# A change to a kernel

A Trainium2 kernel in raw Bass. Each change is traced through the code before it is run; then its result is given, and at the end why.

## The inputs

The reference program's inputs, by name, type and shape:

~~~text
L0_attn_x: float32 [2, 512, 256]
L0_attn_Wq: float32 [2048, 256]
L0_attn_Wk: float32 [2048, 256]
L0_attn_Wv: float32 [2048, 256]
L0_attn_Wo: float32 [256, 2048]
L0_ffn_router_w: float32 [32, 256]
L0_ffn_gate_w: float32 [32, 96, 256]
L0_ffn_up_w: float32 [32, 96, 256]
L0_ffn_down_w: float32 [32, 256, 96]
L1_attn_w_norm: float32 [256]
L1_attn_W_in: float32 [256, 1024]
L1_attn_conv_w: float32 [4, 512]
L1_attn_conv_b: float32 [512]
L1_attn_W_xp: float32 [512, 160]
L1_attn_W_dt: float32 [128, 512]
L1_attn_b_dt: float32 [512]
L1_attn_A_log: float32 [512, 16]
L1_attn_D: float32 [512]
L1_attn_W_out: float32 [512, 256]
L1_ffn_gate_cp: float32 [2033]
L1_ffn_up_cp: float32 [2033]
L1_ffn_down_cp: float32 [2033]
L2_attn_nu_log: float32 [32]
L2_attn_theta_log: float32 [32]
L2_attn_B_re: float32 [32, 256]
L2_attn_B_im: float32 [32, 256]
L2_attn_C_re: float32 [256, 32]
L2_attn_C_im: float32 [256, 32]
L2_attn_D: float32 [256]
L2_ffn_lut: float32 [16]
L2_ffn_gate_idx: int32 [688, 256]
L2_ffn_up_idx: int32 [688, 256]
L2_ffn_down_idx: int32 [256, 688]
L3_attn_w_q: float32 [256, 2048]
L3_attn_b_q: float32 [2048]
L3_attn_w_k: float32 [256, 2048]
L3_attn_b_k: float32 [2048]
L3_attn_w_v: float32 [256, 2048]
L3_attn_b_v: float32 [2048]
L3_attn_w_o: float32 [2048, 256]
L3_attn_b_o: float32 [256]
L3_ffn_router_scale: float32 [256]
L3_ffn_gate_w: float32 [256, 8]
L3_ffn_gate_up: float32 [8, 256, 512]
L3_ffn_down: float32 [8, 256, 256]
L3_ffn_per_expert_scale: float32 [8]
~~~

## The kernel

This version passes the check below. Parts that the changes do not touch are left out, as marked.

~~~python
from contextlib import ExitStack
import numpy as np
import concourse.bass as bass
from concourse import mybir
FP32 = mybir.dt.float32
FP32R = mybir.dt.float32r
BF16 = mybir.dt.bfloat16
INT32 = mybir.dt.int32
ACT = mybir.ActivationFunctionType
ALU = mybir.AluOpType
AXIS = mybir.AxisListType
P = 128
BATCH, T, D = 2, 512, 256
# ... lines 14 to 18 left out
QK_SCALE = float(HD) ** -0.5
# ... lines 20 to 22 left out
GROUPS = 8
F0 = E0 * I0 // GROUPS
F3 = E3 * I3 // GROUPS
CH, NS, RANK, TAPS = 512, 16, 128, 4
KC = CH // P
# ... lines 28 to 40 left out
        self.sem = ctx.enter_context(nc.semaphore(name))
        self.base = 0
    def at(self, n):
        return self.base + n
# ... lines 45 to 54 left out
    def all(self, instruction):
        self.link(instruction)
        self.wait()
class Machine:
    def __init__(self, nc, ctx, dram):
        self.nc, self.ctx, self.dram = nc, ctx, dram
        self.signals = {}
        sb = lambda name, shape, dt=FP32: ctx.enter_context(nc.sbuf_tensor(name, shape, dt))
# ... lines 63 to 83 left out
        self.banks = ctx.enter_context(nc.psum_tensor("banks", [P, 6, 512], FP32))
    def hold_parts(self, stage_ctx):
        sb = self.local(stage_ctx)
        self.xnT_parts_of[1] = [sb(f"xnT_{part}1", [P, KD, T], FP32R) for part in ("high", "low")]
    def hold_projection(self, stage_ctx):
        sb = self.local(stage_ctx)
# ... lines 90 to 96 left out
    def sig(self, name):
        if name not in self.signals:
            self.signals[name] = Signal(self.nc, self.ctx, name)
        return self.signals[name]
# ... lines 101 to 150 left out
def transition(m, ctx):
    nc, dram = m.nc, m.dram
    sb = m.local(ctx)
# ... lines 154 to 172 left out
    def scalar(act):
        act.wait_ge(loaded.sem, loaded.at(16 * len(constants)))
        chain = Chain(act, act_chain)
# ... lines 176 to 183 left out
        nc.scalar.activation(lru[:, 7:8], lru[:, 6:7], ACT.Exp, scale=-1.0).then_inc(lru_act.sem, 1)
# ... lines 185 to 191 left out
        chain = Chain(dve, lru_chain)
# ... lines 193 to 220 left out
def powers(m, ctx):
    nc, lru = m.nc, m.lru
    sb = m.local(ctx)
# ... lines 224 to 226 left out
    def gpsimd(pool):
        chain = Chain(pool, lru_chain)
        multiply = lambda out, a, b: nc.gpsimd.tensor_tensor(out, a, b, ALU.mult)
# ... lines 230 to 252 left out
        sb = m.local(ctx)
        self.m = m
        self.rows = sb("spline_rows", [P, 8, 3, D])
        self.loaded, self.chain = m.sig("points_loaded"), m.sig("pool_chain")
# ... lines 257 to 269 left out
        chain = Chain(pool, self.chain)
# ... lines 271 to 294 left out
class RowsBeside:
    def __init__(self, spline, bank):
        self.m, self.rows, self.bank = spline.m, spline.rows, bank
        self.turned, self.stored = self.m.sig("rows_turned"), self.m.sig("turned_stored")
    def tensor(self, pe, n, half):
        nc, m = self.m.nc, self.m
        if n or half:
            pe.wait_ge(self.stored.sem, self.stored.at(2 * n + half))
# ... lines 303 to 308 left out
    def scalar(self, act, n, half):
# ... lines 310 to 312 left out
        if half:
            src = m.banks[:, self.bank, 0:2 * P].rearrange("p (k c) -> p k c", k=KD)
            nc.scalar.activation(m.spline_down[:, 2 * q:2 * q + 2, side * P:(side + 1) * P], src, ACT.Copy)\
              .then_inc(self.stored.sem, 1)
# ... lines 317 to 322 left out
        last.then_inc(self.stored.sem, 1)
# ... lines 324 to 326 left out
class TableWeights:
    LINKS = 4 + 4 + 4
    def __init__(self, m, sb, first, lent=None):
        self.m, self.at = m, first
# ... lines 331 to 339 left out
        self.loaded, self.chain = m.sig("table_loaded"), m.sig("table_chain")
# ... lines 341 to 345 left out
    def start(self, sp):
        sp.dma_start(self.table[:], self.m.dram["lut"].broadcast_to([P, LUT])).then_inc(self.loaded.sem, 16)
# ... lines 348 to 351 left out
    def part(self, dve, g, par, pair, quarter):
        nc, chain = self.m.nc, Chain(dve, self.chain, self.LINKS * g)
        carry = lambda n: nc.vector.memset(self.carrier[:, n:n + 1], 0.0)
        chain.n = (0, 4, 4, 8)[quarter]
# ... lines 356 to 360 left out
        if quarter == 1:
            chain.wait()
            dve.sem_inc(self.read.sem, 1)
            dve.sem_inc(self.bits_ready.sem, 1)
# ... lines 365 to 404 left out
class Norm:
    def __init__(self, m, b, layer, banks, xn_free=None):
        self.m, self.b, self.layer, self.banks, self.xn_free = m, b, layer, banks, xn_free
        self.x, self.xnT, self.parts, self.rms = m.x_of[b], m.xnT_of[b], m.xnT_parts_of[b], m.rms_of[b]
        self.split = layer != 1
# ... lines 410 to 417 left out
        self.chain = None
    def stats(self, dve):
        m, nc = self.m, self.m.nc
        self.chain = chain = Chain(dve, self.ln_chain)
# ... lines 422 to 443 left out
    def scale(self, dve):
        m, nc, chain = self.m, self.m.nc, self.chain
# ... lines 446 to 467 left out
    def store(self, act, k):
        nc, bank = self.m.nc, self.m.banks[:, self.banks[k], :]
# ... lines 470 to 479 left out
    def add_input(self, pool):
        pool.wait_ge(self.normed.sem, self.normed.at(NT))
        self.m.nc.gpsimd.tensor_tensor(self.x[:], self.x[:], self.m.xn[:], ALU.add).then_inc(self.added.sem, 1)
# ... lines 483 to 570 left out
        sb = self.sb = m.local(ctx)
# ... lines 572 to 592 left out
def attention(m, layer, ctx, spline=None, ahead=None, buffers=None, norm_here=False):
# ... lines 594 to 612 left out
    sb, QK, VALUES = buffers.sb, buffers.QK, buffers.VALUES
# ... lines 614 to 633 left out
        b, at = SCORE_AT[i]
# ... lines 635 to 637 left out
    def turned_tile(k, of=None):
# ... lines 639 to 643 left out
    def high_qk(act, par, use):
        act.wait_ge(loaded[par].sem, loaded[par].at(16 * use))
        nc.scalar.activation(parts[par][0][:, 0:QK], raw[par][:, 0:QK], ACT.Copy).then_inc(qk_split_high.sem, 1)
    def high_values(act, par, use):
        act.wait_ge(values_loaded[par].sem, values_loaded[par].at(16 * use))
        nc.scalar.activation(values_parts[par][0][:], raw_values[par][:], ACT.Copy).then_inc(values_high.sem, 1)
# ... lines 650 to 676 left out
    def first_scalar(act):
        high_qk(act, 0, 1)
        high_values(act, 0, 1)
        nc.scalar.activation(parts[0][0][:, QK:], raw[0][:, QK:], ACT.Copy).then_inc(wo_high.sem, 1)
# ... lines 681 to 701 left out
    def tensor(pe):
# ... lines 703 to 801 left out
        pe.sem_inc(added.sem, 1)
# ... lines 803 to 828 left out
    def vector(dve):
# ... lines 830 to 845 left out
        def turn_rest(h, chain):
# ... lines 847 to 851 left out
            nc.vector.tensor_tensor(qkT[0:64], rot[:], qk_psum[0:64], ALU.add).then_inc(qk_ready.sem, 1)
# ... lines 853 to 858 left out
        def softmax(h, chain, next_turned=False):
# ... lines 860 to 925 left out
    def scalar(act):
        def spread_rest(h):
            if rotary:
                act.wait_ge(qk_projected.sem, qk_projected.at(2 * h + 2))
                nc.scalar.activation(qkT[64:P], qk_psum[64:P], ACT.Copy).then_inc(qk_rest_ready.sem, 1)
# ... lines 931 to 935 left out
        def store_v(n, half, par):
            act.wait_ge(v_projected.sem, v_projected.at(n + 1))
            out = v[par][:, 2 * half:2 * half + 2].rearrange("p t c -> p (t c)")
            nc.scalar.activation(out, v_psum, ACT.Copy).then_inc(v_ready.sem, 1)
        def exponentials(h):
            act.wait_ge(max_ready.sem, max_ready.at(h + 1))
            for i in (3, 2, 1, 0):
                last = nc.scalar.activation(prob_tile(i), score_tile(i), ACT.Exp, bias=neg_max[:, i:i + 1],
                                            scale=QK_SCALE, accum_out=row_sum[:, i:i + 1])
# ... lines 945 to 950 left out
        def store_y(h):
            act.wait_ge(attended.sem, attended.at(h + 1))
            if rotary:
                nc.scalar.activation(yT[:], v_psum, ACT.Copy, scale=1.0 / 3.0).then_inc(y_ready.sem, 1)
            else:
                nc.scalar.activation(yT[:], v_psum, ACT.Identity, bias=bias_of(h, 2)).then_inc(y_ready.sem, 1)
        def high_wo(h, par):
            act.wait_ge(added.sem, added.at(h))
            nc.scalar.activation(parts[par][0][:, QK:], raw[par][:, QK:], ACT.Copy).then_inc(wo_high.sem, 1)
# ... lines 960 to 1037 left out
        self.multiply, self.turn, self.add, self.activate = multiply, turn, add, activate
        self.store_turned, self.store_low, self.gate, self.close = store_turned, store_low, gate, close
        self.act_out, self.hidden = act_out, hidden
def gated_mlp_engines(m, shape, sb, first_bank, gate_up, down, scale_of, split, turned_banks=2, lent=None):
    nc = m.nc
    gate_done, gated, hidden_ready = m.sig("gate_up_done"), m.sig("gated"), m.sig("hidden_ready")
    hidden_turned, hiddenT_ready, added = m.sig("hidden_turned"), m.sig("hiddenT_ready"), m.sig("group_added")
    F, R = shape.cols, len(shape.rows)
    if lent is None:
        act_out = [sb(f"act_out{i}", [P, F])[:] for i in range(2)]
        hidden = [sb(f"hidden{i}", [P, F])[:] for i in range(2)]
        hiddenT = [sb(f"hiddenT{i}", [P, R, P], FP32R if split else FP32)[:] for i in range(2)]
        hiddenT_low = [sb(f"hiddenT_low{i}", [P, R, P], FP32R)[:] for i in range(2)] if split else None
    else:
        act_out, hidden, hiddenT, hiddenT_low = lent
# ... lines 1053 to 1062 left out
    def multiply(t, par, gpar):
        gate, up, both = gate_up_psum(par)
        if split:
            outs = [both] if both is not None else [gate, up]
            for w, out in enumerate(outs):
                for k in range(KD):
                    left = [part[:, k, t * P:(t + 1) * P] for part in m.xnT_parts]
                    right = [part if both is not None else part[:, w] for part in gate_up(gpar, k)]
                    last = exact_product(nc, out, left, right, k == 0, k == KD - 1)
            last.then_inc(gate_done.sem, 1)
            return
        if both is not None:
            for k in range(KD):
                last = nc.tensor.matmul(both, m.xnT[:, k, t * P:(t + 1) * P], gate_up(gpar, k),
                                        start=k == 0, stop=k == KD - 1)
        else:
            for w, out in enumerate((gate, up)):
                for k in range(KD):
                    last = nc.tensor.matmul(out, m.xnT[:, k, t * P:(t + 1) * P], gate_up(gpar, k)[:, w],
                                            start=k == 0, stop=k == KD - 1)
        last.then_inc(gate_done.sem, 1)
    def turn(pe, n, par, bank=None):
        bank = par if bank is None else bank
        pe.wait_ge(hidden_ready.sem, hidden_ready.at(n + 1))
# ... lines 1087 to 1092 left out
    def add(pe, n, t, par, gpar):
        pe.wait_ge(hiddenT_ready.sem, hiddenT_ready.at(n + 1))
        if split:
            pe.wait_ge(low_ready.sem, low_ready.at(n + 1))
            for r, rows in enumerate(shape.rows):
                left = [hiddenT[par][0:rows, r], hiddenT_low[par][0:rows, r]]
                last = exact_product(nc, m.acc_tile(t), left, [part[0:rows] for part in down(gpar, r)],
                                     False, False, skip_group_check=True)
            last.then_inc(added.sem, 1)
            return
        for r, rows in enumerate(shape.rows):
            last = nc.tensor.matmul(m.acc_tile(t), hiddenT[par][0:rows, r], down(gpar, r)[0:rows],
                                    start=False, stop=False, skip_group_check=True)
        last.then_inc(added.sem, 1)
    def activate(act, n, par):
        act.wait_ge(gate_done.sem, gate_done.at(n + 1))
        nc.scalar.activation(act_out[par], gate_up_psum(par)[0], shape.act).then_inc(gated.sem, 1)
    def store_turned(act, n, par, bank=None):
        bank = par if bank is None else bank
# ... lines 1112 to 1125 left out
    def gate(dve, n, g, t, par):
# ... lines 1127 to 1136 left out
        last.then_inc(hidden_ready.sem, 1)
# ... lines 1138 to 1148 left out
def mixture(m, layer, ctx, table_at=None, buffers=None, rows=None, norm=None):
# ... lines 1150 to 1152 left out
    F, R = shape.cols, len(shape.rows)
# ... lines 1154 to 1160 left out
    ITEMS = NT * GROUPS
# ... lines 1162 to 1166 left out
    sb = m.local(ctx)
# ... lines 1168 to 1184 left out
    multiply, turn, add = mlp.multiply, mlp.turn, mlp.add
# ... lines 1186 to 1194 left out
    def load_router(sp):
        sp.dma_start(router[:], router_dram).then_inc(loaded.sem, 16)
        if layer == 3:
            sp.dma_start(router_scale[:], m.dram["router_scale"]).then_inc(loaded.sem, 16)
            sp.dma_start(per_expert[:], m.dram["per_expert"].broadcast_to([P, E])).then_inc(loaded.sem, 16)
# ... lines 1200 to 1229 left out
    def tensor(pe):
        pe.sem_inc(added.sem, 1)
# ... lines 1232 to 1266 left out
        chain = Chain(dve, dve_chain)
# ... lines 1268 to 1276 left out
        chain = chains[0]
# ... lines 1278 to 1295 left out
    def vector(dve):
# ... lines 1297 to 1299 left out
        chain = chains[0]
# ... lines 1301 to 1330 left out
        for n in range(ITEMS - TAIL, ITEMS):
# ... lines 1332 to 1335 left out
    def high_gu(act, g, gpar, use):
        act.wait_ge(experts_loaded[gpar].sem, experts_loaded[gpar].at(use))
        nc.scalar.activation(parts[gpar][0][:, 0:GU], raw[gpar][:, 0:GU], ACT.Copy)\
          .then_inc(gu_high.sem, 1)
    def high_down(act, g, gpar):
        if not (isinstance(g, int) and g < 2):
            act.wait_ge(added.sem, added.at(NT * (g - 1) + 1))
        nc.scalar.activation(parts[gpar][0][:, GU:], raw[gpar][:, GU:], ACT.Copy)\
# ... lines 1344 to 1349 left out
    def scalar(act):
        def step_act(n, c, pair, final=False):
            if not (final and n == ITEMS - 1):
# ... lines 1353 to 1380 left out
        for n in range(ITEMS - TAIL, ITEMS):
            step_act(n, n % UNROLL, n // UNROLL, final=n >= ITEMS - UNROLL)
        if norm:
            norm.scalar(act, norm.phases - 1)
    def gpsimd(pool):
        def low(columns, high, split, g, gpar):
            pool.wait_ge(high.sem, high.at(g + 1))
            nc.gpsimd.tensor_tensor(parts[gpar][1][:, columns], raw[gpar][:, columns],
                                    parts[gpar][0][:, columns].bitcast(FP32), ALU.subtract)\
              .then_inc(split.sem, 1)
# ... lines 1391 to 1422 left out
    return Stage(close, sync, tensor, vector, scalar, gpsimd), ahead, (added, ITEMS + 1)
def state_space(m, b, ctx, norm, load_in):
# ... lines 1425 to 1431 left out
    dt_done, dt_taken, softplus_step, logged = (m.sig("dt_done"), m.sig("dt_taken"), m.sig("softplus_step"),
                                                m.sig("softplus_logged"))
# ... lines 1434 to 1439 stand in the diff
                                             m.sig("z_gated"))
    y_taken, gated_y, joined = m.sig("y_taken"), m.sig("gated_y"), m.sig("joined")
    multiplied, bent, hidden_ready = m.sig("gate_up_done"), m.sig("gated"), m.sig("hidden_ready")
    dve_chain = m.sig("dve_chain")
    DECAYS, INFLOWS, PRODUCTS = 2, 4, 3
# ... lines 1445 to 1465 stand in the diff
        NORM_VECTOR[48] = norm.scale_again
# ... lines 1467 to 1473 left out
    sb = m.local(ctx)
    u, silu_z = sb("u", [P, KC, T]), sb("silu_z", [P, KC, T])
    delta, du = sb("delta", [P, KC, T]), sb("du", [P, KC, T])
    Bs, Cs = sb("Bs", [P, NS, T]), sb("Cs", [P, NS, T])
    rings = sb("rings", [P, INFLOWS + PRODUCTS, T])
    inflow, product = rings[:, 0:INFLOWS], rings[:, INFLOWS:]
    state = sb("state", [P, 3, T])
# ... lines 1481 to 1502 stand in the diff
        sp.dma_start(w_xp, dram["w_xp"]).then_inc(xp_loaded.sem, 16)
# ... lines 1504 to 1506 left out
    def tensor(pe):
        def project(out, column, done):
            for k in range(KD):
                last = nc.tensor.matmul(out, m.w_in[:, k, column * P:(column + 1) * P], m.xmT[k],
                                        start=k == 0, stop=k == KD - 1)
# ... lines 1512 to 1541 stand in the diff
                for k in range(KD):
                    last = nc.tensor.matmul(out, m.spline_gu[:, k, w, f * P:(f + 1) * P], m.xnT[:, k, half],
                                            start=k == 0, stop=k == KD - 1)
            last.then_inc(multiplied.sem, 1)
        def add(i):
            pe.wait_ge(hidden_ready.sem, hidden_ready.at(i + 1))
            for t in range(2):
                nc.tensor.matmul(m.acc_tile(i % 2 * 2 + t), hidden[i % 2][:, t * P:(t + 1) * P],
                                 m.spline_down[:, i // 2], start=False, stop=False, skip_group_check=True)
        def join(c):
            if c == 0:
                pe.wait_ge(out_loaded.sem, out_loaded.at(16))
            pe.wait_ge(gated_y.sem, gated_y.at(c + 1))
            for t in range(NT):
# ... lines 1556 to 1561 stand in the diff
            project(x_psum(c), c, x_projected)
        clear_acc(m, pe)
        pe.wait_ge(xp_loaded.sem, xp_loaded.at(16))
        for k in range(KC):
            pe.wait_ge(u_ready.sem, u_ready.at(k + 1))
            last = to_bc(k)
            if k == KC - 1:
# ... lines 1569 to 1571 left out
        pe.wait_ge(loaded.sem, loaded.at(16 * len(loads)))
        pe.wait_ge(dt_in.sem, dt_in.at(1))
# ... lines 1574 to 1587 stand in the diff
                pe.wait_ge(y_taken.sem, y_taken.at(c - 1))
# ... lines 1589 to 1606 stand in the diff
                pe.wait_ge(z_taken.sem, z_taken.at(KC))
# ... lines 1608 to 1613 stand in the diff
        def take_x(c):
            act.wait_ge(x_projected.sem, x_projected.at(c + 1))
            nc.scalar.activation(conv[:, c], x_psum(c), ACT.Identity, scale=vec[:, c, TAPS - 1:TAPS],
                                 bias=vec[:, c, 4:5]).then_inc(first_tap.sem, 1)
# ... lines 1618 to 1624 stand in the diff
        def relu_dt(c):
            nc.scalar.activation(delta[:, c], dt_psum(c), ACT.Relu, bias=vec[:, c, 5:6]).then_inc(dt_taken.sem, 1)
        def exp_dt(c, step):
            act.wait_ge(softplus_step.sem, softplus_step.at(step))
            nc.scalar.activation(du[:, c], du[:, c], ACT.Exp, scale=-1.0).then_inc(softplus_step.sem, 1)
        def ln_dt(c, step):
            act.wait_ge(softplus_step.sem, softplus_step.at(step))
            nc.scalar.activation(du[:, c], du[:, c], ACT.Ln, bias=1.0).then_inc(logged.sem, 1)
# ... lines 1633 to 1641 left out
        nc.scalar.preload_act_table_set("natural_log_exp_and_others")
        act.wait_ge(loaded.sem, loaded.at(16 * len(loads)))
# ... lines 1644 to 1654 stand in the diff
                act.wait_ge(delta_ready.sem, delta_ready.at(c + 1))
            act.wait_ge(scanned.sem, scanned.at(step + 1))
            if step == 1:
                act.wait_ge(dt_taken.sem, dt_taken.at(1))
            nc.scalar.activation(decay_psum(step), delta[:, c], ACT.Exp, scale=A[:, c, n:n + 1])\
              .then_inc(decay_ready.sem, 1)
# ... lines 1661 to 1671 stand in the diff
                relu_dt(RELU_AT[step])
            if step in EXP_AT:
                exp_dt(EXP_AT[step], 6)
            if step in LN_AT:
                ln_dt(LN_AT[step], 5 + LN_AT[step])
            if step == TABLE_AT:
                nc.scalar.preload_act_table_set("exp_and_others")
            if step in Z_BEND:
                z = Z_BEND[step]
                act.wait_ge(z_projected.sem, z_projected.at(z + 1))
                if z < 2:
                    nc.scalar.activation(silu_z[:, z], z_psum, ACT.Tanh, scale=0.5).then_inc(z_bent.sem, 1)
                else:
                    nc.scalar.activation(silu_z[:, z], z_psum, ACT.Copy).then_inc(z_taken.sem, 1)
# ... lines 1686 to 1691 left out
        for c in (2, 3):
            act.wait_ge(z_taken.sem, z_taken.at(KC))
            nc.scalar.activation(silu_z[:, c], silu_z[:, c], ACT.Silu).then_inc(z_gated.sem, 1)
    def vector(dve):
        chain = Chain(dve, dve_chain)
        dve.wait_ge(vec_loaded.sem, vec_loaded.at(16))
        for c in range(KC):
            dve.wait_ge(first_tap.sem, first_tap.at(c + 1))
            for j in range(TAPS - 2, -1, -1):
                back = TAPS - 1 - j
                last = nc.vector.scalar_tensor_tensor(conv[:, c, back:], x_psum(c)[:, 0:T - back], vec[:, c, j:j + 1],
                                                      conv[:, c, back:], ALU.mult, ALU.add)
# ... lines 1704 to 1706 left out
        dve.wait_ge(a_ready.sem, a_ready.at(1))
        chain.link(nc.vector.tensor_scalar(A[:], A[:], -1.0, None, ALU.mult))
        dve.wait_ge(bc_done.sem, bc_done.at(1))
        chain.all(nc.vector.tensor_copy(split[0:2 * NS], bc_psum))
        chain.all(nc.vector.tensor_tensor(rest, bc_psum, split[0:2 * NS], ALU.subtract))
        chain.all(nc.vector.tensor_copy(mid, rest))
        chain.link(nc.vector.tensor_copy(split[2 * NS:4 * NS], mid))
        nc.vector.tensor_tensor(split[4 * NS:6 * NS], rest, mid, ALU.subtract).then_inc(bc_split.sem, 1)
# ... lines 1715 to 1739 stand in the diff
            nc.vector.tensor_tensor_scan(state[:, step % 3], decay_psum(step), inflow[:, step % INFLOWS],
                                         0.0, ALU.mult, ALU.add).then_inc(scanned.sem, 1)
        def take_y(c):
            dve.wait_ge(summed.sem, summed.at(2 * NS * (c // 2 + 1) - 1 + c % 2 + PRODUCTS))
            nc.vector.scalar_tensor_tensor(u[:, c], u[:, c], vec[:, c, 6:7], y_psum(c), ALU.mult, ALU.add)\
              .then_inc(y_taken.sem, 1)
        def gate_z(c):
            dve.wait_ge(z_bent.sem, z_bent.at(c + 1))
            nc.vector.scalar_tensor_tensor(silu_z[:, c], silu_z[:, c], 1.0, z_psum, ALU.add, ALU.mult)\
# ... lines 1749 to 1759 left out
        for step in range(STEPS):
            c, n = channel_of(step), state_of(step)
            if step + 1 < STEPS:
                scan(step + 1)
# ... lines 1764 to 1780 stand in the diff
                gate_y(Y_GATE[step])
            if step in NORM_VECTOR:
# ... lines 1783 to 1785 left out
        for c in (2, 3):
            take_y(c)
# ... lines 1788 to 1806 stand in the diff
                pool.wait_ge(dt_taken.sem, dt_taken.at(2))
                nc.gpsimd.tensor_tensor(delta[:, late], delta[:, late], du[:, late], ALU.add)\
                  .then_inc(delta_ready.sem, 1)
            if step in DELTA_TIMES:
                late = DELTA_TIMES[step]
                pool.wait_ge(delta_ready.sem, delta_ready.at(late + 1))
                nc.gpsimd.tensor_tensor(du[:, late], delta[:, late], u[:, late], ALU.mult)\
# ... lines 1814 to 1819 stand in the diff
            in_loaded.close(16)
# ... lines 1821 to 1828 stand in the diff
                     (hidden_ready, ITEMS)):
            s.close(n)
    return Stage(close, sync, tensor, vector, scalar, gpsimd), (joined, KC)
def clear_acc(m, pe):
    for h in range(2):
        m.nc.tensor.matmul(m.acc[:, h, :], m.ident_bf[0:1], m.mask_bf[0:1, 0:1].broadcast_to([1, T]), start=True,
                           stop=False, skip_group_check=True)
def linear_recurrence(m, b, ctx, parts, norm, split_here):
# ... lines 1837 to 1839 left out
    ITEMS = 2 * NT
    N2 = 2 * STATES
    STEPS = 9
    sb = m.local(ctx)
# ... lines 1844 to 1855 left out
    multiply, turn, add = mlp.multiply, mlp.turn, mlp.add
    activate, store_turned, gate = mlp.activate, mlp.store_turned, mlp.gate
    store_low = mlp.store_low
    lru_psum = m.banks[0:N2, 4 + 1, :]
    NORM_AT = {0: (0,), 1: (1,), 4: (2,), 5: (3, 4), 6: (5,), 7: (6, 7)}
    norm_phases = lambda n: NORM_AT.get(n, ())
    def sync(sp):
        sp.dma_start(w_b[:], dram["lru_b"]).then_inc(loaded.sem, 16)
        sp.dma_start(w_c[:], dram["lru_c"]).then_inc(loaded.sem, 16)
        sp.dma_start(skip[:], dram["lru_d"].broadcast_to([P, D])).then_inc(skip_loaded.sem, 16)
    def tensor(pe):
# ... lines 1867 to 1879 left out
        multiply(0, 0, 0)
        for n in range(ITEMS):
            if n < NT:
                double(2 * n + 1)
            if n + 1 < ITEMS:
                if n + 1 == NT and split_here:
                    pe.wait_ge(piece_split.sem, piece_split.at(3))
                multiply((n + 1) % NT, (n + 1) % 2, (n + 1) // NT)
# ... lines 1888 to 1892 left out
            if n:
                add(pe, n - 1, (n - 1) % NT, (n - 1) % 2, (n - 1) // NT)
            for phase in norm_phases(n):
                norm.tensor(pe, phase)
        pe.wait_ge(h_ready.sem, h_ready.at(STEPS + 1))
# ... lines 1898 to 1900 left out
        add(pe, ITEMS - 1, NT - 1, 1, 1)
    def vector(dve):
# ... lines 1903 to 1906 left out
        def double(s):
# ... lines 1908 to 1910 left out
            nc.vector.tensor_tensor(h[:, shift:], h[:, shift:], lru_psum[:, shift:], ALU.add)\
# ... lines 1912 to 1914 left out
        for n in range(ITEMS):
# ... lines 1916 to 1918 left out
            if n + 1 < ITEMS:
# ... lines 1920 to 1923 left out
    def scalar(act):
        def high(piece):
            at = slice(*pieces[piece])
            nc.scalar.activation(parts[0][:, at], m.lut_w[:, at], ACT.Copy).then_inc(piece_high.sem, 1)
# ... lines 1928 to 1938 left out
    def gpsimd(pool):
# ... lines 1940 to 1948 left out
        nc.gpsimd.tensor_tensor(m.x_of[b][:], m.x_of[b][:], extra[:], ALU.add).then_inc(skip_step.sem, 1)
# ... lines 1950 to 1961 left out
def join(m, b, done, also=None, out=None):
    nc, x = m.nc, m.x_of[b]
    joined, stored = m.sig("sequence_joined"), m.sig("sequence_stored")
    def vector(dve):
# ... lines 1966 to 1968 left out
        for h in range(2):
            x_pair = x[:, 2 * h:2 * h + 2].rearrange("p t d -> p (t d)")
            nc.vector.tensor_tensor(x_pair, x_pair, m.acc[:, h, :], ALU.add).then_inc(joined.sem, 1)
    def sync(sp):
        for h in range(2):
            sp.wait_ge(joined.sem, joined.at(h + 1))
            sp.dma_start(out[b, h * 2 * P:(h + 1) * 2 * P].rearrange("(t p) d -> p t d", p=P),
                         x[:, 2 * h:2 * h + 2]).then_inc(stored.sem, 16)
    return Stage(lambda: joined.close(2), sync=sync if out is not None else None, vector=vector)
def wait_stored(m):
    stored = m.sig("sequence_stored")
    def sync(sp):
        sp.wait_ge(stored.sem, stored.at(BATCH * 32))
# ... lines 1982 to 1994 left out
def hybrid_stack_kernel(nc, dram, out):
    with ExitStack() as ctx:
        m = Machine(nc, ctx, dram)
        with ExitStack() as projection_ctx:
# ... lines 1999 to 2016 left out
            for b in range(BATCH):
                with ExitStack() as layer_ctx:
                    m.turn_to(b)
                    z_projected = m.sig("ss_z_projected")
                    norm = Norm(m, 1 - b, 1 + b, (2, 2), (z_projected.sem, z_projected.at(KC)))
# ... lines 2022 to 2040 left out
def shape_constants():
# ... lines 2042 to 2050 left out
    rows = np.arange(6 * NS)[:, None] % (2 * NS) == np.arange(2 * NS)[None, :]
    out["ones"] = np.ones((1, P), f32)
    out["select"] = rows.astype(bf16)
# ... lines 2054 to 2057 left out
    base, frac, at = spline_grid()
# ... lines 2059 to 2074 left out
    at = i - 1 - base[:, None]
# ... lines 2076 to 2080 left out
def by_rows(w, rows=P):
    return np.ascontiguousarray(w.reshape(-1, rows, w.shape[-1]).transpose(1, 0, 2))
def laid_out(v):
# ... lines 2084 to 2106 left out
    out["router0"] = by_rows(v["L0_ffn_router_w"].T)
# ... lines 2108 to 2110 left out
    out["router3"] = by_rows(v["L3_ffn_gate_w"])
    out["experts3"] = experts(gate_up(gu[:, :, 0].reshape(D, -1), gu[:, :, 1].reshape(D, -1)),
                              down(v["L3_ffn_down"].reshape(E3 * I3, D)))
    out["router_scale"] = np.ascontiguousarray(v["L3_ffn_router_scale"].reshape(KD, P).T)
# ... lines 2115 to 2121 stand in the diff
                          v["L1_attn_D"][None]])
    out["ss_vec"] = np.ascontiguousarray(vec.reshape(7, KC, P).transpose(2, 1, 0))
    out["a_log"] = by_rows(v["L1_attn_A_log"])
# ... lines 2125 to 2129 left out
    out["lru_b"] = by_rows(np.concatenate([v["L2_attn_B_re"], v["L2_attn_B_im"]]).T)
# ... lines 2131 to 2141 left out
def kernel(**inputs):
    import concourse.bacc as bacc
    from concourse.bass_utils import run_bass_kernel_spmd
    arrays = laid_out({name: np.asarray(a) for name, a in inputs.items()})
    arrays.update(shape_constants())
    arrays = {f"in_{name}": np.ascontiguousarray(a) for name, a in arrays.items()}
    nc = bacc.Bacc("TRN2", target_bir_lowering=False, num_devices=1)
    dram = {name[3:]: nc.dram_tensor(name, a.shape, mybir.dt.from_np(a.dtype), kind="ExternalInput").ap()
            for name, a in arrays.items()}
# ... lines 2151 to 2154 left out
~~~

## The check

Each version is built for the chip and then run in the instruction-level simulator with its race detector on. The run must end, and the outputs must be finite and agree with the reference within bounds. A version can fail by a data race, a semaphore race, a deadlock, NaN or inf, wrong values, a read of memory that it has not written, or a refusal by the build. The simulator fills memory that was never written with NaN and refuses most reads of bytes that still belong to an earlier tile.

## Change 1, to the kernel above

~~~diff
--- before.py
+++ after.py
@@ -1434,6 +1434,7 @@
     a_ready, delta_ready, du_ready = m.sig("a_ready"), m.sig("delta_ready"), m.sig("du_ready")
     first_spread, first_stored = m.sig("first_spread"), m.sig("first_stored")
     spread, stored = m.sig("bc_spread"), m.sig("bc_stored")
+    own_inflow, half_taken, up_taken = m.sig("own_inflow"), m.sig("half_gate_taken"), m.sig("up_taken")
     inflow_ready, decay_ready, scanned = m.sig("inflow_ready"), m.sig("decay_ready"), m.sig("scanned")
     product_ready, summed = m.sig("product_ready"), m.sig("summed")
     z_projected, z_bent, z_taken, z_gated = (m.sig("ss_z_projected"), m.sig("z_bent"), m.sig("z_taken"),
@@ -1445,21 +1446,26 @@
     STEPS = KC * NS
     channel_of = lambda step: 2 * (step // (2 * NS)) + step % 2
     state_of = lambda step: step // 2 % NS
-    SPREADS, FIRST, LEAD = 2 * NS, 3, 6
+    ROWS = [("B", 0), ("B", 1)] + [row for n in range(NS - 2) for row in (("C", n), ("B", n + 2))] + \
+           [("C", NS - 2), ("C", NS - 1)]
+    NROWS = len(ROWS)
+    place = {row: r for r, row in enumerate(ROWS)}
+    LEAD = 4
     HALF = T // 2
     ITEMS = INTER1 // P * 2
-    GATE_AT = {7 + i * 54 // (ITEMS - 1): i for i in range(ITEMS)}
-    ADD_AT = {step + 1: i for step, i in GATE_AT.items()}
+    GATE_AT = {9 + i * 52 // (ITEMS - 1): i for i in range(ITEMS)}
+    ADD_AT = {step + 3: i for step, i in GATE_AT.items()}
     TANH_AT = {step + 2: i for step, i in GATE_AT.items()}
-    MULTIPLY_FIRST = 3
-    ABS_AT, RELU_AT = {0: 3, 2: 2}, {0: 3, 3: 2}
-    EXP_AT, LN_AT, TABLE_AT = {4: 2, 5: 3}, {6: 2, 7: 3}, 8
-    DELTA_ADD, DELTA_TIMES = {10: 2, 18: 3}, {14: 2, 22: 3}
+    FINISH_AT = {step + 5: i for step, i in GATE_AT.items()}
+    MULTIPLY_FIRST = 4
+    ABS_AT, RELU_AT = {0: 3, 4: 2}, {0: 3, 5: 2}
+    EXP_AT, LN_AT, TABLE_AT = {6: 2, 7: 3}, {8: 2, 9: 3}, 10
+    DELTA_ADD, DELTA_TIMES = {12: 2, 20: 3}, {16: 2, 24: 3}
     Z_AT = {28: 0, 31: 1, 35: 2, 38: 3}
     Z_BEND = {31: 0, 34: 1, 38: 2, 41: 3}
     Z_GATE = {30: 0, 33: 1}
     Y_GATE = {35: 0, 36: 1}
-    JOIN_AT = {37: 0, 41: 1}
+    JOIN_AT = {40: 0, 42: 1}
     NORM_VECTOR = {37: norm.stats, 42: norm.scale}
     NORM_ROOT = 40
     if norm.with_xm:
@@ -1481,22 +1487,22 @@
     w_out = sb("w_out", [P, KC, D])
     vec, A = sb("vec", [P, KC, 7]), sb("A", [P, KC, NS])
     select, split = sb("select", [6 * NS, 2 * NS], BF16), sb("bc_parts", [6 * NS, T], BF16)
-    act_out, hidden = sb("act_out", [P, HALF]), [sb(f"hidden{i}", [P, HALF]) for i in range(2)]
+    hidden, half_gate = [sb(f"hidden{i}", [P, HALF]) for i in range(2)], sb("half_gate", [P, HALF])
     rank_in, w_dt = Bs[:, NS - 2], Bs[:, NS - 1]
     w_xp = product.rearrange("p a t -> p (a t)")[:, 0:KC * (RANK + 2 * NS)].rearrange("p (k c) -> p k c", k=KC)
     rest, mid = state[0:2 * NS, 1], state[0:2 * NS, 2].bitcast(BF16)[:, 0:T]
     conv = delta
     bank = lambda i: m.banks[:, i, :]
     x_psum = lambda c: bank((4, 5, 2, 3)[c])
-    rank_psum, bc_psum = bank(0), m.banks[0:2 * NS, 1, :]
+    rank_psum, wide_psum, bc_psum = bank(0), bank(1), m.banks[0:2 * NS, 1, :]
     dt_psum = lambda c: bank((4, 5, 0, 3)[c])
-    first_psum = lambda j: bank(2 - j % 2)
     decay_psum = lambda step: bank(1 + 2 * (step % DECAYS))
     y_psum = lambda c: bank(4 + c % 2)
     gate_psum, up_psum = m.banks[:, 0, 0:HALF], m.banks[:, 0, HALF:]
-    spread_psum, z_psum = bank(2), bank(2)
-    row_of = lambda j: (j % 2) * NS + j // 2
-    home_of = lambda j: (Cs if j % 2 else Bs)[:, j // 2]
+    z_psum = bank(2)
+    row_of = lambda r: (NS if ROWS[r][0] == "C" else 0) + ROWS[r][1]
+    home_of = lambda r: (Cs if ROWS[r][0] == "C" else Bs)[:, ROWS[r][1]]
+    row_psum = lambda r: bank(1 if r == 1 else 2)
     loads = [(w_dt, dram["w_dt"]), (A[:], dram["a_log"]), (select[:], dram["select"])]
     def sync(sp):
         sp.dma_start(vec[:], dram["ss_vec"]).then_inc(vec_loaded.sem, 16)
@@ -1512,30 +1518,25 @@
             last.then_inc(done.sem, 1)
         def project_z(c):
             if c == 0:
-                pe.wait_ge(stored.sem, stored.at(SPREADS - FIRST))
+                pe.wait_ge(stored.sem, stored.at(NROWS - 1))
             else:
                 pe.wait_ge(z_taken.sem, z_taken.at(c))
             project(z_psum, KC + c, z_projected)
         def to_rank(k):
-            return nc.tensor.matmul(rank_psum, w_xp[:, k, 0:RANK], u[:, k], start=k == 0, stop=k == KC - 1)
+            return nc.tensor.matmul(rank_psum, w_xp[:, k, 2 * NS:], u[:, k], start=k == 0, stop=k == KC - 1)
         def to_bc(k):
-            return nc.tensor.matmul(bc_psum, w_xp[:, k, RANK:], u[:, k], start=k == 0, stop=k == KC - 1)
+            return nc.tensor.matmul(wide_psum, w_xp[:, k, 0:P], u[:, k], start=k == 0, stop=k == KC - 1)
         def to_dt(c):
             nc.tensor.matmul(dt_psum(c), w_dt[:, c * P:(c + 1) * P], rank_in, start=True, stop=True)\
               .then_inc(dt_done.sem, 1)
-        def spread_row(j, out):
-            r = row_of(j)
-            return nc.tensor.matmul(out, select[:, r:r + 1].broadcast_to([6 * NS, P]), split[:], start=True, stop=True)
-        def spread_first(j):
-            if j >= 2:
-                pe.wait_ge(first_stored.sem, first_stored.at(j - 1))
-            spread_row(j, first_psum(j)).then_inc(first_spread.sem, 1)
-        def spread_next(j):
-            if j == FIRST:
-                pe.wait_ge(first_stored.sem, first_stored.at(FIRST))
-            else:
-                pe.wait_ge(stored.sem, stored.at(j - FIRST))
-            spread_row(j, spread_psum).then_inc(spread.sem, 1)
+        def spread_row(r):
+            if r == 2:
+                pe.wait_ge(first_stored.sem, first_stored.at(1))
+            elif r > 2:
+                pe.wait_ge(stored.sem, stored.at(r - 1))
+            of = row_of(r)
+            nc.tensor.matmul(row_psum(r), select[:, of:of + 1].broadcast_to([6 * NS, P]), split[:],
+                             start=True, stop=True).then_inc((first_spread if r == 0 else spread).sem, 1)
         def multiply(i):
             f, half = i // 2, slice(i % 2 * HALF, (i % 2 + 1) * HALF)
             for w, out in enumerate((gate_psum, up_psum)):
@@ -1556,6 +1557,7 @@
                 last = nc.tensor.matmul(m.acc_tile(t), u[:, c, t * P:(t + 1) * P], w_out[:, c],
                                         start=False, stop=False, skip_group_check=True)
             last.then_inc(joined.sem, 1)
+        pe.sem_inc(summed.sem, PRODUCTS)
         if load_in:
             pe.wait_ge(in_loaded.sem, in_loaded.at(16))
         for c in range(KC):
@@ -1574,14 +1576,12 @@
         to_dt(0)
         to_dt(1)
         pe.wait_ge(bc_split.sem, bc_split.at(1))
-        spread_first(0)
-        spread_first(1)
+        spread_row(0)
+        spread_row(1)
         to_dt(2)
         to_dt(3)
-        spread_first(2)
-        for j in range(FIRST, LEAD):
-            spread_next(j)
-        pe.sem_inc(summed.sem, PRODUCTS)
+        for r in range(2, LEAD + 1):
+            spread_row(r)
         for step in range(STEPS):
             c, n = channel_of(step), state_of(step)
             if c >= 2 and n == 0:
@@ -1589,18 +1589,19 @@
             pe.wait_ge(product_ready.sem, product_ready.at(step + 1))
             nc.tensor.matmul(y_psum(c), m.ident[:], product[:, step % PRODUCTS], start=n == 0, stop=n == NS - 1)\
               .then_inc(summed.sem, 1)
-            if step + LEAD < SPREADS:
-                spread_next(step + LEAD)
+            if step + LEAD + 1 < NROWS:
+                spread_row(step + LEAD + 1)
             if step in JOIN_AT:
                 join(JOIN_AT[step])
             if step == MULTIPLY_FIRST:
                 pe.wait_ge(dt_taken.sem, dt_taken.at(2))
                 multiply(0)
             if step in ADD_AT:
-                item = ADD_AT[step]
-                add(item)
-                if item + 1 < ITEMS:
-                    multiply(item + 1)
+                add(ADD_AT[step])
+            if GATE_AT.get(step, ITEMS) + 1 < ITEMS:
+                item = GATE_AT[step] + 1
+                pe.wait_ge(up_taken.sem, up_taken.at(item))
+                multiply(item)
             if step in Z_AT:
                 project_z(Z_AT[step])
             if step in NORM_TURN:
@@ -1608,6 +1609,7 @@
                 norm.turn(pe, NORM_TURN[step])
             if step in XM_TURN:
                 norm.turn_again(pe, XM_TURN[step])
+        add(ITEMS - 1)
         join(2)
         join(3)
     def scalar(act):
@@ -1618,7 +1620,6 @@
         def silu_u(c):
             act.wait_ge(conv_ready.sem, conv_ready.at(c + 1))
             nc.scalar.activation(u[:, c], conv[:, c], ACT.Silu).then_inc(u_ready.sem, 1)
-        steps = [0]
         def abs_dt(c):
             act.wait_ge(dt_done.sem, dt_done.at(c + 1))
             nc.scalar.activation(du[:, c], dt_psum(c), ACT.Abs, bias=vec[:, c, 5:6]).then_inc(softplus_step.sem, 1)
@@ -1644,11 +1645,15 @@
         nc.scalar.activation(A[:], A[:], ACT.Exp).then_inc(a_ready.sem, 1)
         act.wait_ge(low_rank.sem, low_rank.at(1))
         nc.scalar.activation(rank_in, rank_psum, ACT.Copy).then_inc(dt_in.sem, 1)
+        def store_row(r):
+            act.wait_ge(spread.sem, spread.at(r))
+            nc.scalar.activation(home_of(r), row_psum(r), ACT.Copy).then_inc(stored.sem, 1)
         for c in range(2):
             abs_dt(c)
             exp_dt(c, 2 * c + 1)
             ln_dt(c, 2 * c + 2)
-        act.wait_ge(first_stored.sem, first_stored.at(2))
+        store_row(1)
+        act.wait_ge(stored.sem, stored.at(1))
         for step in range(STEPS):
             c, n = channel_of(step), state_of(step)
             if n == 0:
@@ -1661,11 +1666,12 @@
             if step in TANH_AT:
                 item = TANH_AT[step]
                 act.wait_ge(multiplied.sem, multiplied.at(item + 1))
-                nc.scalar.activation(act_out[:], gate_psum, ACT.Tanh, scale=0.5).then_inc(bent.sem, 1)
-            j = step + LEAD - 4
-            if FIRST <= j < SPREADS:
-                act.wait_ge(spread.sem, spread.at(j - FIRST + 1))
-                nc.scalar.activation(home_of(j), spread_psum, ACT.Copy).then_inc(stored.sem, 1)
+                if item:
+                    act.wait_ge(hidden_ready.sem, hidden_ready.at(item))
+                nc.scalar.activation(half_gate[:], gate_psum, ACT.Copy, scale=0.5).then_inc(half_taken.sem, 1)
+                nc.scalar.activation(hidden[item % 2][:], gate_psum, ACT.Tanh, scale=0.5).then_inc(bent.sem, 1)
+            if 1 <= step < NROWS - 1:
+                store_row(step + 1)
             if step in ABS_AT:
                 abs_dt(ABS_AT[step])
             if step in RELU_AT:
@@ -1715,25 +1721,27 @@
         def relu_dt(c):
             dve.wait_ge(softplus_step.sem, softplus_step.at(2 * c + 1))
             chain.link(nc.vector.tensor_scalar(delta[:, c], dt_psum(c), vec[:, c, 5:6], 0.0, ALU.add, ALU.max))
-        def store_first(j):
-            dve.wait_ge(first_spread.sem, first_spread.at(j + 1))
-            nc.vector.tensor_copy(home_of(j), first_psum(j)).then_inc(first_stored.sem, 1)
         def finish_delta(c):
             dve.wait_ge(logged.sem, logged.at(c + 1))
             chain.wait()
             nc.vector.tensor_tensor(delta[:, c], delta[:, c], du[:, c], ALU.add).then_inc(delta_ready.sem, 1)
             dve.wait_ge(delta_ready.sem, delta_ready.at(c + 1))
             nc.vector.tensor_tensor(du[:, c], delta[:, c], u[:, c], ALU.mult).then_inc(du_ready.sem, 1)
-        store_first(0)
+        dve.sem_inc(scanned.sem, DECAYS)
         relu_dt(0)
+        dve.wait_ge(first_spread.sem, first_spread.at(1))
+        nc.vector.tensor_copy(home_of(0), row_psum(0)).then_inc(first_stored.sem, 1)
         finish_delta(0)
-        store_first(1)
         relu_dt(1)
         finish_delta(1)
-        store_first(2)
-        dve.sem_inc(scanned.sem, DECAYS)
+        dve.wait_ge(first_stored.sem, first_stored.at(1))
+        dve.wait_ge(du_ready.sem, du_ready.at(2))
+        nc.vector.tensor_tensor(inflow[:, 1], du[:, 1], Bs[:, 0], ALU.mult).then_inc(own_inflow.sem, 1)
         def scan(step):
-            dve.wait_ge(inflow_ready.sem, inflow_ready.at(step + 1))
+            if step == 1:
+                dve.wait_ge(own_inflow.sem, own_inflow.at(1))
+            else:
+                dve.wait_ge(inflow_ready.sem, inflow_ready.at(max(step, 1)))
             dve.wait_ge(decay_ready.sem, decay_ready.at(step + 1))
             if step >= 3:
                 dve.wait_ge(product_ready.sem, product_ready.at(step - 2))
@@ -1764,17 +1772,16 @@
             if c >= 2 and n == 0:
                 take_y(c - 2)
             dve.wait_ge(scanned.sem, scanned.at(step + 1 + DECAYS))
-            if 2 * n + 1 >= FIRST and step < SPREADS and step % 2 == 0:
-                dve.wait_ge(stored.sem, stored.at(2 * n + 2 - FIRST))
+            if step < 2 * NS and step % 2 == 0:
+                dve.wait_ge(stored.sem, stored.at(place["C", n]))
             dve.wait_ge(summed.sem, summed.at(step + 1))
             nc.vector.tensor_tensor(product[:, step % PRODUCTS], state[:, step % 3], Cs[:, n], ALU.mult)\
               .then_inc(product_ready.sem, 1)
             if step in GATE_AT:
                 item = GATE_AT[step]
                 dve.wait_ge(bent.sem, bent.at(item + 1))
-                chain.all(nc.vector.scalar_tensor_tensor(act_out[:], act_out[:], 1.0, up_psum, ALU.add, ALU.mult))
-                nc.vector.scalar_tensor_tensor(hidden[item % 2][:], act_out[:], 0.5, gate_psum, ALU.mult, ALU.mult)\
-                  .then_inc(hidden_ready.sem, 1)
+                bend = hidden[item % 2][:]
+                nc.vector.scalar_tensor_tensor(bend, bend, 1.0, up_psum, ALU.add, ALU.mult).then_inc(up_taken.sem, 1)
             if step in Z_GATE:
                 gate_z(Z_GATE[step])
             if step in Y_GATE:
@@ -1788,19 +1795,29 @@
             gate_y(c)
         dve_chain.close(chain.n)
     def gpsimd(pool):
+        def finish(i):
+            pool.wait_ge(half_taken.sem, half_taken.at(i + 1))
+            pool.wait_ge(up_taken.sem, up_taken.at(i + 1))
+            bend = hidden[i % 2][:]
+            nc.gpsimd.tensor_tensor(bend, bend, half_gate[:], ALU.mult).then_inc(hidden_ready.sem, 1)
         for step in range(STEPS):
             c, n = channel_of(step), state_of(step)
+            if step == 1:
+                continue
             if n == 0:
                 pool.wait_ge(du_ready.sem, du_ready.at(c + 1))
-            if step < SPREADS and step % 2 == 0:
-                if 2 * n < FIRST:
-                    pool.wait_ge(first_stored.sem, first_stored.at(2 * n + 1))
-                else:
-                    pool.wait_ge(stored.sem, stored.at(2 * n + 1 - FIRST))
+            if step == 0:
+                pool.wait_ge(first_stored.sem, first_stored.at(1))
+            elif step < 2 * NS and step % 2 == 0:
+                pool.wait_ge(stored.sem, stored.at(place["B", n]))
+            if step == 3:
+                pool.wait_ge(du_ready.sem, du_ready.at(2))
             if step >= INFLOWS:
                 pool.wait_ge(scanned.sem, scanned.at(step + 1 - INFLOWS + DECAYS))
             nc.gpsimd.tensor_tensor(inflow[:, step % INFLOWS], du[:, c], Bs[:, n], ALU.mult)\
               .then_inc(inflow_ready.sem, 1)
+            if step in FINISH_AT:
+                finish(FINISH_AT[step])
             if step in DELTA_ADD:
                 late = DELTA_ADD[step]
                 pool.wait_ge(logged.sem, logged.at(late + 1))
@@ -1814,6 +1831,7 @@
                   .then_inc(du_ready.sem, 1)
             if step == NORM_ADD:
                 norm.add_input(pool)
+        finish(ITEMS - 1)
     def close():
         norm.close()
         if load_in:
@@ -1821,8 +1839,9 @@
         for s, n in ((vec_loaded, 16), (xp_loaded, 16), (loaded, 16 * len(loads)), (out_loaded, 16),
                      (x_projected, KC), (first_tap, KC), (conv_ready, KC), (u_ready, KC), (low_rank, 1), (dt_in, 1),
                      (bc_done, 1), (bc_split, 1), (dt_done, KC), (dt_taken, 2), (softplus_step, 8), (logged, KC),
-                     (a_ready, 1), (delta_ready, KC), (du_ready, KC), (first_spread, FIRST), (first_stored, FIRST),
-                     (spread, SPREADS - FIRST), (stored, SPREADS - FIRST), (inflow_ready, STEPS),
+                     (a_ready, 1), (delta_ready, KC), (du_ready, KC), (first_spread, 1), (first_stored, 1),
+                     (spread, NROWS - 1), (stored, NROWS - 1), (inflow_ready, STEPS - 1), (own_inflow, 1),
+                     (half_taken, ITEMS), (up_taken, ITEMS),
                      (decay_ready, STEPS), (scanned, STEPS + DECAYS), (product_ready, STEPS),
                      (summed, STEPS + PRODUCTS), (z_projected, KC), (z_bent, 2), (z_taken, KC), (z_gated, 2),
                      (y_taken, KC), (gated_y, KC), (joined, KC), (multiplied, ITEMS), (bent, ITEMS),
@@ -2115,7 +2134,7 @@
     out["per_expert"] = v["L3_ffn_per_expert_scale"].reshape(1, E3)
     out["w_norm"] = np.ascontiguousarray(v["L1_attn_w_norm"].reshape(KD, P).T)
     out["w_in"] = by_rows(v["L1_attn_W_in"])
-    out["w_xp"] = by_rows(v["L1_attn_W_xp"])
+    out["w_xp"] = by_rows(np.roll(v["L1_attn_W_xp"], 2 * NS, axis=1))
     out["w_dt"] = v["L1_attn_W_dt"]
     out["w_out"] = by_rows(v["L1_attn_W_out"])
     vec = np.concatenate([v["L1_attn_conv_w"], v["L1_attn_conv_b"][None], v["L1_attn_b_dt"][None],
~~~

### Trace

1. Hunks in order.
 - Signals: new semaphores own_inflow, half_taken and up_taken.
 - Constants: ROWS/NROWS/place replace SPREADS/FIRST. LEAD becomes 4; the gate, add, finish, abs, relu, exp, ln, delta and join steps move.
 - Buffers: act_out [P,256] leaves and half_gate [P,256] enters, so space is equal. wide_psum is bank 1, row_psum is bank 1 for row 1 and bank 2 otherwise.
 - PE: w_xp columns are re-cut, one spread_row replaces two helpers, and sem_inc(summed) moves to the front. multiply moves to the gate steps, and add(ITEMS-1) follows the loop.
 - ACT: store_row is added, with Copy to half_gate and Tanh into hidden.
 - DVE: row 0 only, scanned is incremented earlier, inflow 1 is its own, and the gate is one instruction.
 - Pool: finish(i), and step 1 is skipped.
 - close counts change. Host: W_xp is rolled by 32.

2. Do the re-cut columns still name the same weights? The old slices put rank in 0:128 and B/C in 128:160. `np.roll(..., 2 * NS, axis=1)` moves B/C to 0:32 and rank to 32:160. `w_xp[:, k, 2 * NS:]` is 128 wide. `w_xp[:, k, 0:P]` fills 128 partitions of bank 1, of which `bc_psum` reads 0:32, the B/C columns. The other 96 rows are never read. Row 1 later overwrites bank 1 only after `bc_split`, whose increment follows every bc_psum read. Values agree.

3. Row numbering. B0=0, B1=1, C(n)=2n+2 for n up to 13, B(n)=2n-1 for n from 2 to 15, C14=30, C15=31; NROWS=32. Row 0 uses first_spread/first_stored. Row r≥1 brings spread and stored to exactly r, so `stored.at(place[...])` is the right count. ACT stores row 1 before its loop and rows 2 to 31 at steps 1 to 30, 31 in all, matching close. `row_of` gives n for B and 16+n for C, as before.

4. Bank 2 reuse. Row 2 waits first_stored 1 (DVE has copied row 0); row r>2 waits stored r-1. z_psum waits stored 31. Bank 1: row 1 is read by ACT, and ACT waits `stored.at(1)` before decay 0 writes bank 1. Bank 3: decay 1 still waits dt_taken 1, and abs_dt(3)/relu_dt(3) stay at step 0. Closed.

5. Does ACT still see A negated before its first decay? Its old wait on first_stored 2 is gone. Decay 0 waits delta_ready 1; DVE issues that add after `chain.wait()` in finish_delta, and the chain includes the A multiply. That wait closes it.

6. Inflows. Pool increments at steps 0,2,3,...: step s≥2 yields count s. scan(s) waits `max(step, 1)`: scan 0 waits 1, scan 2 waits 2, scan 63 waits 63 = STEPS-1. scan 1 waits own_inflow. DVE's write of inflow 1 waits first_stored 1 and du_ready 2, covering both inputs. Pool step 5 overwrites slot 1 after scanned 4, of which 2 are the seed, so scans 0 and 1 are done. Pool step 2 waits stored 1 (B1), step 3 waits du_ready 2. Correct.

7. Does the early `pe.sem_inc(summed.sem, PRODUCTS)` disturb the previous sequence's waits? A sequencer increment may overtake matmuls in flight. DVE's last waits there are summed 66 and 67. PE's join(3) waits gated_y 4, which DVE issues after take_y(3), so both waits have been met before PE leaves. Inside this stage, could product 0 overwrite w_xp, which it aliases, too early? It follows scan 0, decay 0, delta_ready, dt_done, dt_in and low_rank for the rank reads, and bc_done for the rest. The seed on scanned moves to DVE, the engine whose scans increment it; ACT orders its decays by step 4.

8. Softplus schedule. softplus_step: channels 0 and 1 give 4, abs 3 gives 5, abs 2 gives 6 at step 4. Exp at 6 and 7 both wait 6 and give 7 and 8; Ln at 8 and 9 wait 7 and 8. The exp table is set at 10, the first Tanh is at 11. multiply(0) writes bank 0, also dt_psum(2), after dt_taken 2 at ACT step 5. Pool's DELTA_ADD at 12 waits logged 3 (ACT step 8). Channel 3's du is ready at pool step 24, before step 33.

9. Gate pipeline. INTER1 is left out; spline_rows has 8 blocks of three D-wide rows, which suggests 1024 and ITEMS=16. Gates: 9,12,15,19,22,26,...,57,61, spacing 3 or 4. Item i: ACT writes half_gate and hidden at g+2, DVE multiplies by up at g, Pool finishes at g+5, PE adds at g+3. The value is 0.5·g·(1+tanh(g/2))·up, as before.

10. Can Tanh overwrite hidden[item%2] while PE still reads it for add(item-2)? Tanh waits multiplied item+1. multiply(item) is issued at gate(item-1); add(item-2) is at gate(item-2)+3, no later, and in an equal step the ADD block is first: at step 12 add(0) precedes multiply(2). The Trainium skill's TensorE page says matmuls start and complete in program order, so multiplied implies the add is done. This would need spacing under 3, i.e. ITEMS above 18, to fail.

11. half_gate has one buffer: ACT waits hidden_ready item, so finish(item-1) has read it. Bank 0: multiply(item+1) waits up_taken, which follows bent, which follows both ACT reads; ACT is strict FIFO by the Trainium skill's TensorE page. DVE reads up_psum only after bent, and ACT's next read waits the next multiplied, so the engines do not meet in bank 0. Pool touches only SBUF and waits half_taken and up_taken. Closed.

12. Deadlock, middle trip. PE step 12 spreads row 17, waiting stored 16 at ACT step 15. ACT 14 holds Tanh 1: it needs multiplied 2 (PE step 9) and hidden_ready 1 (Pool 14). Pool 14 needs scans to 10, row 13 (ACT 12) and up_taken 1 (DVE 9). ACT 15 needs scans to 13, issued at DVE step 12 before that step's gate; product 11 needs sums to 8 only. No cycle. Add(0) at PE 12 then waits Pool 14, which needs nothing of PE past 9.

13. Deadlock at the start: PE's row 4 before its loop waits stored 3 at ACT step 2, which needs scan 0 only; that needs Pool 0 and decay 0. Row 9 at PE 4 waits ACT 7, needing scan 5 (DVE 4) and sums to 0 for product 3. No cycle. At Z: PE 28 waits stored 31 at ACT 30, needing scan 28; DVE 30 waits ACT 31, whose Tanh (gate 29) needs PE 26 and Pool 31. No cycle.

14. Last trips: gate 57 finishes at Pool 62, is added at PE 60. Gate 61 has Tanh at ACT 63; its add (64) and finish (66) fall outside the loops and are issued by the explicit calls. No item is dropped or doubled. NORM_ADD's step is left out; norm.scale is issued at DVE 42, and gates after it wait finishes from Pool 45 on, so a normal position adds no cycle.

15. Weighing. No fault is found. The riskiest new access is ACT's Tanh straight into hidden[item % 2], closed by `act.wait_ge(multiplied.sem, multiplied.at(item + 1))` together with the PE issue order of ADD before multiply. What remains is the unseen INTER1 and NORM_ADD. The forecast is a pass.

Verdict before the run: it passes the check (chance of passing: 83 in 100).

### Result

The version passed the check. It also gave the right result on a Trainium2 chip.

## Why change 1 passed

A near version failed with a data race:

~~~text
RaceCondition: Single-core race (core 0)
WRITE(hidden0_10) without proper synchronization with prior op READ(hidden0_10) which is PE instruction #3558, but this WRITE is only synchronized with PE instructions through #3557.
Prior Instruction I-7152 :  PE Matmult wait:S[hidden_ready]>=65 out=[dt.float32@acc_set:[[1024, 128], [1, 256]]] in=[dt.float32@spline_down_set:[[2048, 128], [1, 256]], dt.float32@hidden0_10_set:[[256, 128], [1, 128]]] start_tensor_calc=False stop_tensor_calc=False tile_size=(128, 128) tile_position=(0, 0) 
[cut]
~~~

From that version to this one:

~~~diff
--- before.py
+++ after.py
@@ -1597,10 +1597,10 @@
                 pe.wait_ge(dt_taken.sem, dt_taken.at(2))
                 multiply(0)
+            if step in ADD_AT:
+                add(ADD_AT[step])
             if GATE_AT.get(step, ITEMS) + 1 < ITEMS:
                 item = GATE_AT[step] + 1
                 pe.wait_ge(up_taken.sem, up_taken.at(item))
                 multiply(item)
-            if step in ADD_AT:
-                add(ADD_AT[step])
             if step in Z_AT:
                 project_z(Z_AT[step])
~~~

The easiest place to break was the reuse of `hidden[item % 2]`. ACT's Tanh writes it directly, and two matmuls of `add(item - 2)` read it. The Tanh waits `multiplied.at(item + 1)` and `hidden_ready.at(item)`. The second counts Pool's finishes and says nothing of PE reads, so only `multiplied` covers the adds.

If ITEMS is 16, as the trace guessed, every gate spacing up to step 15 is 3, so ADD_AT (gate + 3) puts `add(0)` at step 12, where `multiply(2)` is also issued. In this version `if step in ADD_AT:` stands first. The TensorE page of the Trainium skill states that matmuls start and complete in program order, so multiplied 3 implies that `add(0)` has read hidden 0.

The near version issued `multiply(2)` first. Its message names a PE read of hidden0_10 with `wait:S[hidden_ready]>=65`, likely `add(0)` if the semaphore's base was 64. The write is synchronized only through #3557, likely the last matmul of `multiply(2)`. The unordered read is #3558, the next PE instruction. The cut message does not print the writer; likely it is the Tanh of item 2. The rule that decides the case, that a wait covers PE only up to the instruction that increments, comes from the message; the block order comes from the code.

The trace in hindsight. The forecast was right. Step 10 decided it: it named this buffer, step 12 and the ADD block standing first, which is exactly what the near version reversed.

Step 7 is false in "The seed on scanned moves to DVE": `dve.sem_inc(scanned.sem, DECAYS)` was already on DVE and only moved earlier there.

Step 9 guessed INTER1 as 1024 and ITEMS as 16, and steps 12 to 14 rest on that. Step 14 assumed "a normal position" for NORM_ADD, whose value is left out. The pass settles that the simulator run ended with neither a deadlock nor a race reported; it does not print either value.

To carry over. When an activation is written straight into a double buffer that matmuls read, check that the PE instruction whose semaphore the writer waits on is the last matmul that reads that slot or a matmul or transpose issued after it, also where both fall in the same loop step.
